# A change to a kernel

A Trainium2 kernel in raw Bass. Each change is traced through the code before it is run; then its result is given, and at the end why.

## The inputs

From the reference program:

~~~python
kernel_name = 'mk_vit_tower_d1_tok_img512_r4_4118a8'
~~~

The reference program's inputs, by name, type and shape:

~~~text
x: float32 [64, 3, 176, 208]
L0_tok_W: float32 [128, 768]
L0_tok_b: float32 [128]
L0_tok_cls_token: float32 [1, 1, 128]
L0_tok_pos_emb: float32 [1, 144, 1]
L0_attn_Wq: float32 [128, 128]
L0_attn_Wk: float32 [128, 128]
L0_attn_Wv: float32 [128, 128]
L0_attn_Wb: float32 [8, 128]
L0_attn_mixing: float32 [8, 128]
L0_attn_Wd: float32 [128, 128]
L0_attn_bd: float32 [128]
L0_ffn_gate_w: float32 [16, 128]
L0_ffn_expert_bias: float32 [16]
L0_ffn_shared_gate_up: float32 [256, 128]
L0_ffn_shared_down: float32 [128, 128]
L0_ffn_expert_gate_up: float32 [16, 256, 128]
L0_ffn_expert_down: float32 [16, 128, 128]
~~~

## The kernel

This version passes the check below. Parts that the changes do not touch are left out, as marked.

~~~python
from contextlib import ExitStack
import concourse.bass as bass
from concourse import mybir
F32 = mybir.dt.float32
F32R = mybir.dt.float32r
I32 = mybir.dt.int32
ALU = mybir.AluOpType
ACT = mybir.ActivationFunctionType
AX = mybir.AxisListType
D = 128
B = 64
NP = 143
L = NP + 1
T = B * L
PK = 6
IMG_LOAD = 2
H = 8
DH = D // H
PAIR = 2 * L
PAIRS = B // 2
HL = H * L
QT = HL // 128
SC = L // 2
TC = 512
TILES = T // TC
E = 16
NE = E + 1
TOPK = 3
EPS = 1e-5
LOWEST = -3.0e38
XN = 4
XC = 384
XT = XN * XC
XSTEPS = T // XT
def after(eng, sem, n):
    if not isinstance(n, int) or n > 0:
        eng.wait_ge(sem, n)
def norm_stage(nc, name, resid, xn, centre, mean_col, select, eye, eps, loads=()):
    N = 3
    Q = N * TC // 128
    STEPS = TILES // N
    with ExitStack() as ctx:
        def sb(what, shape, dt=F32):
            return ctx.enter_context(nc.sbuf_tensor(f"{name}_{what}", shape, dt))
        def sem(what):
            return ctx.enter_context(nc.semaphore(f"{name}_{what}"))
# ... lines 47 to 50 left out
        inv = sb("inv", [128, 128])
        inv_rows = sb("inv_rows", [128, 128])
        cen_ps = ctx.enter_context(nc.psum_tensor(f"{name}_cen_ps", [D, N, TC], F32))
        inv_ps = ctx.enter_context(nc.psum_tensor(f"{name}_inv_ps", [D, N, TC], F32))
        var_ps = ctx.enter_context(nc.psum_tensor(f"{name}_var_ps", [128, 512], F32))
        turn_ps = ctx.enter_context(nc.psum_tensor(f"{name}_turn_ps", [128, 512], F32))
        x_high, x_split, centred, squared = sem("x_high"), sem("x_split"), sem("centred"), sem("squared")
        var_ready, std_ready, inv_ready = sem("var_ready"), sem("std_ready"), sem("inv_ready")
        loaded = sem("loaded")
        turned, rows_ready, spread, normed = sem("turned"), sem("rows_ready"), sem("spread"), sem("normed")
        block = ctx.enter_context(nc.Block())
        def steps(eng, step):
            for i in range(2):
                step(i, i, False)
            with eng.Fori(1, STEPS // 2 - 1) as i:
                step(i * 2, 0, False)
                step(i * 2 + 1, 1, False)
            for i in range(STEPS - 2, STEPS):
                step(i, i % 2, i == STEPS - 1)
        @block.tensor
        def _(pe):
            def centring(i, k):
                pe.wait_ge(x_split, i * N + k + 1)
                after(pe, squared, (i - 1) * N + k + 1)
                pe.matmul(cen_ps[:, k, :], centre[:, :], x_hi[:, k, :], start=True, stop=False)
                pe.matmul(cen_ps[:, k, :], centre[:, :], x_lo[:, k, :], start=False, stop=True).then_inc(centred, 1)
            def step(i, par, last):
                after(pe, std_ready, i)
                for k in range(N):
                    pe.wait_ge(squared, i * N + k + 1)
                    for q in range(4 * k, 4 * k + 4):
                        mm = pe.matmul(var_ps[:, q:q + 1], sq[:, k, bass.ts(q % 4, 128)], mean_col[:, :],
                                       start=True, stop=True, skip_group_check=True)
                mm.then_inc(var_ready, 1)
                if not last:
                    centring(i + 1, 0)
                    centring(i + 1, 1)
                pe.wait_ge(inv_ready, i + 1)
                pe.transpose(turn_ps[:, 0:128], inv[:, :], eye[:, :]).then_inc(turned, 1)
                if not last:
                    centring(i + 1, 2)
                pe.wait_ge(rows_ready, i + 1)
                for k in range(N):
                    after(pe, normed, (i - 1) * N + k + 1)
                    for q in range(4 * k, 4 * k + 4):
                        mm = pe.matmul(inv_ps[:, k, bass.ts(q % 4, 128)], select[:, q, :], inv_rows[:, :],
                                       start=True, stop=True, skip_group_check=True)
                    mm.then_inc(spread, 1)
            for k in range(N):
                centring(0, k)
            steps(pe, step)
        @block.scalar
        def _(act):
            def step(i, par, last):
                for k in range(N):
                    act.wait_ge(centred, i * N + k + 1)
                    after(act, var_ready, i)
                    act.activation(sq[:, k, :], cen_ps[:, k, :], ACT.Square)
                    after(act, normed, (i - 2) * N + k + 1)
                    act.activation(cen[:, par, k, :], cen_ps[:, k, :], ACT.Copy).then_inc(squared, 1)
                act.wait_ge(var_ready, i + 1)
                after(act, inv_ready, i)
                act.activation(std[:, :], var_ps[:, 0:Q], ACT.Sqrt, bias=eps[:, 0:1]).then_inc(std_ready, 1)
            steps(act, step)
        @block.sync
        def _(sp):
            for dst, src in loads:
                sp.dma_start(dst, src).then_inc(loaded, 16)
            if loads:
                sp.wait_ge(loaded, 16 * len(loads))
        @block.gpsimd
        def _(pool):
            def low_parts(i):
                for k in range(N):
                    pool.wait_ge(x_high, i * N + k + 1)
                    pool.tensor_tensor(x_lo[:, k, :], resid[:, bass.ds(i * (N * TC) + k * TC, TC)],
                                       x_hi[:, k, :].bitcast(F32), ALU.subtract).then_inc(x_split, 1)
            low_parts(0)
            with pool.Fori(1, STEPS) as i:
                low_parts(i)
        @block.vector
        def _(dve):
            def high_parts(i):
                for k in range(N):
                    after(dve, centred, (i - 1) * N + k + 1)
                    dve.tensor_scalar(x_hi[:, k, :], resid[:, bass.ds(i * (N * TC) + k * TC, TC)], 1.0, None,
                                      ALU.mult).then_inc(x_high, 1)
            def step(i, par, last):
                dve.wait_ge(std_ready, i + 1)
                after(dve, turned, i)
                dve.reciprocal(inv[:, 0:Q], std[:, :]).then_inc(inv_ready, 1)
                dve.wait_ge(turned, i + 1)
                after(dve, spread, i * N)
                dve.tensor_copy(inv_rows[:, :], turn_ps[:, 0:128]).then_inc(rows_ready, 1)
                if not isinstance(i, int) or i < STEPS - 2:
                    high_parts(i + 2)
                for k in range(N):
                    dve.wait_ge(spread, i * N + k + 1)
                    dve.tensor_tensor(xn[:, bass.ds(i * (N * TC) + k * TC, TC)], cen[:, par, k, :],
                                      inv_ps[:, k, :], ALU.mult).then_inc(normed, 1)
            dve.memset(inv[:, Q:128], 0.0)
            high_parts(0)
            high_parts(1)
            steps(dve, step)
def tower(nc, xp, w_tok, cols, pos, wq, wk, wv_t, wd_t, gate_t, ebias, egu_t, ed_t, ident, centring, powers, out):
    LC = IMG_LOAD * NP
    outer = ExitStack()
    with outer:
        def sb(name, shape, dt=F32):
            return outer.enter_context(nc.sbuf_tensor(name, shape, dt))
        resid = sb("resid", [D, T])
        xn = sb("xn", [D, T])
        gu_hi = sb("gu_hi", [D, NE, 2 * D], F32R)
        gu_lo = sb("gu_lo", [D, NE, 2 * D], F32R)
        b_hi = sb("b_hi", [D, H, D], F32R)
        b_lo = sb("b_lo", [D, H, D], F32R)
        centre = sb("centre", [D, D], F32R)
        select = sb("select", [D, 12, D])
        mean_col = sb("mean_col", [D, 1])
        ones = sb("ones", [D, D])
        eps = sb("eps", [D, 1])
        eye = sb("eye", [D, D])
        wv_sb = sb("wv_sb", [D, D])
        wd_sb = sb("wd_sb", [D, D])
        gw_sb = sb("gw_sb", [D, E])
        eb_sb = sb("eb_sb", [128, E])
# ... lines 177 to 180 left out
        gates_dram = nc.dram_tensor("gates_dram", (XSTEPS, E, XT), F32, kind="Internal").ap()
        with ExitStack() as ctx:
            def sb2(name, shape, dt=F32):
                return ctx.enter_context(nc.sbuf_tensor(name, shape, dt))
            def sem(name):
                return ctx.enter_context(nc.semaphore(name))
# ... lines 187 to 193 left out
            emb_ps = ctx.enter_context(nc.psum_tensor("emb_ps", [D, 4, 512], F32))
            b_ps = ctx.enter_context(nc.psum_tensor("b_ps", [D, 2, 512], F32))
# ... lines 196 to 208 left out
            LOADS = B // IMG_LOAD
            @block.sync
            def _(sp):
                sp.dma_start(wt_sb[:, :, :], w_tok.rearrange("k p d -> p k d")).then_inc(wt_in, 16)
                sp.dma_start(col_sb[:, :], cols).then_inc(pos_in, 16)
                sp.dma_start(posb[:, :], pos.partition_broadcast(D)).then_inc(pos_in, 16)
                def load(i):
                    for s in range(4):
                        after(sp, mm_done, (i - 1) * 4 + s + 1)
                        sp.dma_start(patches[:, s, :, :],
                                     xp[bass.ds(i * 4 + s, 1)].rearrange("o p k n -> (o p) k n")).then_inc(load_in[s], 16)
                load(0)
                with sp.Fori(1, LOADS // 4) as i:
                    load(i)
            @block.scalar
            def _(act):
                act.dma_start(wq_sb[:, :], wq).then_inc(attn_in, 16)
                act.dma_start(wk_sb[:, :], wk).then_inc(attn_in, 16)
                act.dma_start(wv_sb[:, :], wv_t).then_inc(rest_in, 16)
                act.dma_start(wd_sb[:, :], wd_t).then_inc(rest_in, 16)
                act.dma_start(gw_sb[:, :], gate_t).then_inc(rest_in, 16)
                act.dma_start(eye[:, :], ident).then_inc(rest_in, 16)
                act.dma_start(centre_raw[:, :], centring).then_inc(rest_in, 16)
                act.dma_start(eb_sb[:, :], ebias.partition_broadcast(128)).then_inc(rest_in, 16)
                act.dma_start(pow_sb[:, :], powers).then_inc(rest_in, 16)
                for h in range(0, H, 4):
                    act.wait_ge(b_ready, h // 4 + 1)
                    act.activation(b_hi[:, h:h + 4, :], b_ps[:, h // 4, :].rearrange("p (a b) -> p a b", a=4),
                                   ACT.Copy).then_inc(b_high, 1)
                act.wait_ge(rest_in, 16 * 7)
                act.activation(centre[:, :], centre_raw[:, :], ACT.Copy)
                for q in range(12):
                    act.activation(select[:, q, :], eye[:, q:q + 1].broadcast_to([D, D]), ACT.Copy)
            @block.gpsimd
            def _(pool):
                pool.memset(mean_col[:, :], 1.0 / D)
                pool.memset(ones[:, :], 1.0)
                pool.memset(eps[:, :], EPS)
            @block.tensor
            def _(pe):
                for h in range(H):
                    pe.wait_ge(wkm_ready, h + 1)
                    mm = pe.matmul(b_ps[:, h // 4, bass.ts(h % 4, D)], wq_sb[:, :], wkm[:, h, :],
                                   start=True, stop=True, skip_group_check=True)
                    if h % 4 == 3:
                        mm.then_inc(b_ready, 1)
                pe.wait_ge(wt_in, 16)
                def step(i):
                    for s in range(4):
                        pe.wait_ge(load_in[s], i * 16 + 16)
                        after(pe, stored, (i - 1) * 4 + s + 1)
                        for k in range(PK):
                            mm = pe.matmul(emb_ps[:, s, 0:LC], wt_sb[:, k, :], patches[:, s, k, :],
                                           start=(k == 0), stop=(k == PK - 1))
                        mm.then_inc(mm_done, 1)
                step(0)
                with pe.Fori(1, LOADS // 4) as i:
                    step(i)
# ... lines 267 to 290 left out
        with ExitStack() as ctx:
            def sb3(name, shape, dt=F32):
                return ctx.enter_context(nc.sbuf_tensor(name, shape, dt))
            def sem(name):
                return ctx.enter_context(nc.semaphore(name))
# ... lines 296 to 306 left out
            ps = ctx.enter_context(nc.psum_tensor("attn_ps", [128, 8, 512], F32))
# ... lines 308 to 328 left out
            ORDER = [("s", 0, 0), ("s", 0, 1), ("s", 0, 2), ("y", 0), ("s", 1, 0), ("y", 1), ("y", 2), ("s", 1, 1),
# ... lines 330 to 332 left out
            Y_BY_VECTOR = [0, 1, 2, 3, 4, 6]
            ADD_AT = (0, 1)
            INVERT_AFTER = [("t", 0, 1), ("t", 0, 3)]
            T_BY_VECTOR = [(0, 0), (0, 1), (0, 3), (0, 5), (1, 1), (1, 3), (1, 5)]
# ... lines 337 to 356 left out
            def _(pool):
                def one_round(j, par):
                    if has(j, 0, PAIRS - 2):
                        low_part(j + 1)
                    if has(j, 0, PAIRS - 1):
                        for m in range(2):
                            pool.wait_ge(inv_ready, j * 2 + m + 1)
                            pool.tensor_tensor(probs[:, par, m, :, :], probs[:, par, m, :, :],
                                               inv_sum[:, par, m, :].unsqueeze(2).broadcast_to([128, QT, L]),
                                               ALU.mult).then_inc(probs_ready, 1)
                def low_part(j):
                    pool.wait_ge(x_high, j + 1)
                    pool.tensor_tensor(x_lo[:, :], x_st[:, :], x_hi[:, :].bitcast(F32),
                                       ALU.subtract).then_inc(split_done, 1)
                low_part(0)
                rounds(pool, one_round)
# ... lines 373 to 488 left out
            def _(dve):
                def copy_x(j):
                    src = xn[:, bass.ds(j * PAIR, PAIR)]
                    dve.tensor_scalar(x_st[:, :], src, 1.0, None, ALU.mult)
                    dve.tensor_scalar(x_hi[:, :], src, 1.0, None, ALU.mult).then_inc(x_high, 1)
                def store_v(j, par):
                    values = ps[0:SC, 6, :].rearrange("s (q j o c) -> s q j o c", q=4, j=4, o=2)
# ... lines 496 to 498 left out
                def add_output(j):
                    dve.wait_ge(o_ready, j + 1)
                    cols_ = resid[:, bass.ds(j * PAIR, PAIR)]
                    dve.scalar_tensor_tensor(cols_, ps[:, 7, 0:PAIR], col_sb[:, 2:3], cols_,
                                             ALU.add, ALU.add).then_inc(added, 1)
                def invert(j, par, m):
                    dve.wait_ge(exp_done, j * 2 + m + 1)
                    dve.reciprocal(inv_sum[:, par, m, :], row_sum[:, par, m, :]).then_inc(inv_ready, 1)
                def one_round(j, par):
                    if has(j, 0, PAIRS - 1):
# ... lines 509 to 514 left out
                    for what, *arg in ORDER:
                        if what == "s" and has(j, 0, PAIRS - 1):
# ... lines 517 to 520 left out
                            dve.tensor_reduce(neg_max[:, par, m, 3 * g:3 * g + 3],
                                              ps[:, 3 * m + g, 0:3 * L].rearrange("p (a l) -> p a l", a=3),
                                              AX.X, ALU.max, negate=True).then_inc(max_ready, 1)
                        store(dve, j, par, True, what, *arg)
                        if (what, *arg) in INVERT_AFTER and has(j, 0, PAIRS - 1):
# ... lines 526 to 534 left out
        down_hi = sb("down_hi", [D, NE, D], F32R)
        down_lo = sb("down_lo", [D, NE, D], F32R)
        raw = ExitStack()
        gu_raw = raw.enter_context(nc.sbuf_tensor("gu_raw", [D, NE, 2 * D], F32))
        down_raw = raw.enter_context(nc.sbuf_tensor("down_raw", [D, NE, D], F32))
        norm_stage(nc, "norm2", resid, xn, centre, mean_col, select, eye, eps,
                   [(gu_raw[:, :, :], egu_t), (down_raw[:, :, :], ed_t)])
        with ExitStack() as ctx:
            def sb4(name, shape, dt=F32):
                return ctx.enter_context(nc.sbuf_tensor(name, shape, dt))
            def sem(name):
                return ctx.enter_context(nc.semaphore(name))
            N = 3
            Q = N * TC // 128
            W = E + 8
            note = sb4("note", [D, 1])
            x_copy = sb4("x_copy", [D, N, TC])
# ... lines 552 to 557 left out
            counts = sb4("counts", [1, XSTEPS * Q * E])
            taken = sb4("taken", [1, XSTEPS, E])
# ... lines 560 to 567 left out
            tok_ps = ctx.enter_context(nc.psum_tensor("tok_ps", [128, 512], F32))
            gate_ps = ctx.enter_context(nc.psum_tensor("gate_ps", [E, N, TC], F32))
            count_ps = ctx.enter_context(nc.psum_tensor("count_ps", [128, 512], F32))
            count_ready = sem("count_ready")
            weights_high = sem("weights_high")
            x_copied = sem("x_copied")
            x_used = sem("x_used")
            aff_ready = sem("aff_ready")
            dve_step = sem("dve_step")
            gate_ready = sem("gate_ready")
            gate_turned = sem("gate_turned")
            gate_stored = sem("gate_stored")
            gate_out = sem("gate_out")
            counted = sem("counted")
            flagged = sem("flagged")
            block = ctx.enter_context(nc.Block())
            STEPS = TILES // N
            @block.tensor
            def _(pe):
                def logits(i):
                    after(pe, aff_ready, i)
                    for k in range(N):
                        pe.wait_ge(x_copied, i * N + k + 1)
                        for j in range(4):
                            mm = pe.matmul(tok_ps[:, bass.ts(4 * k + j, E)], x_copy[:, k, bass.ts(j, 128)], gw_sb[:, :],
                                           start=True, stop=True, skip_group_check=True)
                        mm.then_inc(x_used, 1)
                def turn_gates(i):
                    pe.wait_ge(gate_ready, i + 1)
                    pe.matmul(count_ps[0:1, 0:Q * E], ones[:, 0:1], chosen[:, :, :].rearrange("p q e -> p (q e)"),
                              start=True, stop=True).then_inc(count_ready, 1)
                    for k in range(N):
                        after(pe, gate_stored, (i - 1) * N + k + 1)
                        for j in range(4):
                            mm = pe.transpose(gate_ps[:, k, bass.ts(j, 128)], gate[:, 4 * k + j, :], eye[:, :])
                        mm.then_inc(gate_turned, 1)
                logits(0)
                logits(1)
                turn_gates(0)
                with pe.Fori(1, STEPS - 1) as i:
                    logits(i + 1)
                    turn_gates(i)
                turn_gates(STEPS - 1)
            @block.scalar
            def _(act):
                def affinities(i):
                    act.wait_ge(x_used, i * N + N)
                    after(act, gate_ready, i)
                    act.activation(aff[:, :, :], tok_ps[:, 0:Q * E].rearrange("p (q e) -> p q e", e=E),
                                   ACT.Sigmoid).then_inc(aff_ready, 1)
                def store_gates(i):
                    after(act, gate_out, i * 16)
                    for k in range(N):
                        act.wait_ge(gate_turned, i * N + k + 1)
                        act.activation(gate_t_sb[:, k, :], gate_ps[:, k, :], ACT.Identity).then_inc(gate_stored, 1)
                def copy_x(i):
                    after(act, x_used, i * N)
                    act.activation(note[:, :], eps[:, :], ACT.Copy)
                    for k in range(N):
                        act.activation(x_copy[:, k, :], xn[:, bass.ds(i * (N * TC) + k * TC, TC)],
                                       ACT.Copy).then_inc(x_copied, 1)
                copy_x(0)
                affinities(0)
                copy_x(1)
                affinities(1)
                copy_x(2)
                store_gates(0)
                with act.Fori(1, STEPS - 2) as i:
                    affinities(i + 1)
                    copy_x(i + 2)
                    store_gates(i)
                affinities(STEPS - 1)
                store_gates(STEPS - 2)
                store_gates(STEPS - 1)
            @block.gpsimd
            def _(pool):
                for e in range(NE):
                    pool.wait_ge(weights_high, e + 1)
                    pool.tensor_tensor(gu_lo[:, e, :], gu_raw[:, e, :], gu_hi[:, e, :].bitcast(F32), ALU.subtract)
                    pool.tensor_tensor(down_lo[:, e, :], down_raw[:, e, :], down_hi[:, e, :].bitcast(F32),
                                       ALU.subtract)
            @block.vector
            def _(dve):
                dve.memset(score[:, :, :], LOWEST)
                dve.memset(wanted[:, :, :], LOWEST).then_inc(dve_step, 1)
                for e in range(NE):
                    dve.tensor_scalar(gu_hi[:, e, :], gu_raw[:, e, :], 1.0, None, ALU.mult)
                    dve.tensor_scalar(down_hi[:, e, :], down_raw[:, e, :], 1.0, None,
                                      ALU.mult).then_inc(weights_high, 1)
                dve.wait_ge(dve_step, 1)
                CH = 8
                def keep_counts(i):
                    dve.wait_ge(count_ready, i + 1)
                    dve.tensor_scalar(counts[:, bass.ds(i * (Q * E), Q * E)],
                                      count_ps[0:1, 0:Q * E], 1.0, None, ALU.mult).then_inc(counted, 1)
                def step(i):
                    base = i * CH + 1
                    dve.wait_ge(aff_ready, i + 1)
                    dve.tensor_tensor(score[:, :, 0:E], aff[:, :, :],
                                      eb_sb[:, :].unsqueeze(1).broadcast_to([128, Q, E]), ALU.add).then_inc(dve_step, 1)
                    dve.wait_ge(dve_step, base + 1)
                    dve.memset(total_eps[:, :], 0.0)
                    for q in range(Q):
                        a = dve.max(top[:, q, :], score[:, q, 0:E])
                    a.then_inc(dve_step, 1)
                    dve.wait_ge(dve_step, base + 2)
                    dve.tensor_copy(wanted[:, :, 0:TOPK], top[:, :, 0:TOPK]).then_inc(dve_step, 1)
                    dve.wait_ge(dve_step, base + 3)
                    dve.memset(inv[:, :], 0.0)
                    for q in range(Q):
                        a = dve.match_replace(left[:, q, :], wanted[:, q, :], score[:, q, :], LOWEST)
                    a.then_inc(dve_step, 1)
                    if not isinstance(i, int) or i > 0:
                        keep_counts(i - 1)
                    dve.wait_ge(dve_step, base + 4)
                    dve.tensor_scalar(chosen[:, :, :], left[:, :, 0:E], LOWEST, None, ALU.is_le)
                    dve.scalar_tensor_tensor(picked[:, :, :], left[:, :, 0:E], LOWEST, aff[:, :, :],
                                             ALU.is_le, ALU.mult).then_inc(dve_step, 1)
                    dve.wait_ge(dve_step, base + 5)
                    dve.tensor_reduce(total[:, :], picked[:, :, :], AX.X, ALU.add).then_inc(dve_step, 1)
                    dve.wait_ge(dve_step, base + 6)
                    dve.tensor_scalar(total_eps[:, :], total[:, :], 1e-9, None, ALU.add).then_inc(dve_step, 1)
                    dve.wait_ge(dve_step, base + 7)
                    dve.reciprocal(inv[:, :], total_eps[:, :]).then_inc(dve_step, 1)
                    dve.wait_ge(dve_step, base + 8)
                    after(dve, gate_turned, i * N)
                    dve.tensor_tensor(gate[:, :, :], picked[:, :, :],
                                      inv[:, :].unsqueeze(2).broadcast_to([128, Q, E]), ALU.mult).then_inc(gate_ready, 1)
                step(0)
                with dve.Fori(1, STEPS) as i:
                    step(i)
                keep_counts(STEPS - 1)
                dve.wait_ge(counted, STEPS)
                dve.tensor_reduce(taken[:, :, :], counts[:, :].rearrange("o (s q e) -> o s e q", q=Q, e=E),
                                  AX.X, ALU.add).then_inc(flagged, 1)
                dve.wait_ge(flagged, 1)
                dve.scalar_tensor_tensor(bits[:, :, :], taken[:, :, :], 0.5,
                                         pow_sb[:, :].unsqueeze(1).broadcast_to([1, XSTEPS, E]),
                                         ALU.is_gt, ALU.mult).then_inc(flagged, 1)
                dve.wait_ge(flagged, 2)
                dve.tensor_reduce(bit_sum[:, :], bits[:, :, :], AX.X, ALU.add).then_inc(flagged, 1)
                dve.wait_ge(flagged, 3)
                dve.tensor_copy(active[:, :], bit_sum[:, :])
            @block.sync
            def _(sp):
                with sp.Fori(0, STEPS) as i:
                    sp.wait_ge(gate_stored, i * N + N)
                    sp.dma_start(gates_dram[bass.ds(i, 1)].rearrange("o e (k c) -> (o e) k c", k=N),
                                 gate_t_sb[:, :, :]).then_inc(gate_out, 16)
                sp.wait_ge(gate_out, STEPS * 16)
        raw.close()
        with ExitStack() as ctx:
            def sb5(name, shape, dt=F32):
                return ctx.enter_context(nc.sbuf_tensor(name, shape, dt))
            def sem(name):
                return ctx.enter_context(nc.semaphore(name))
# ... lines 724 to 734 left out
            g_ps = ctx.enter_context(nc.psum_tensor("g_ps", [D, 2, 512], F32))
            u_ps = ctx.enter_context(nc.psum_tensor("u_ps", [D, 2, 512], F32))
            acc_ps = ctx.enter_context(nc.psum_tensor("acc_ps", [D, XN, 512], F32))
# ... lines 738 to 753 left out
            block = ctx.enter_context(nc.Block())
            def over_steps(eng, eng_name, shared_unit, routed_unit, counters, closing=lambda i: None):
                used = eng.alloc_register(f"{eng_name}_used")
                def load_used(i):
# ... lines 758 to 790 left out
            def _(sp):
                routed = sp.alloc_register("sp_routed")
                buf = sp.alloc_register("sp_buf")
                sp.reg_mov(routed, 0)
                sp.reg_mov(buf, 0)
                def load_gates(i, e):
                    r, b = sp.snap(routed), sp.snap(buf)
                    sp.wait_ge(gates_free, r + 1)
                    for half in range(2):
                        part = bass.ts(half, XT // 2)
                        sp.wait_ge(gates_in[half], r * 16 + 16)
                        sp.dma_start(gates[:, bass.ds(b + half * (XT // 2), XT // 2)],
                                     gates_dram[bass.ds(i, 1), e - 1, part].partition_broadcast(D)
                                     ).then_inc(gates_in[half], 16)
                    sp.reg_sub(buf, XT, buf)
                over_steps(sp, "sp", lambda i: None, load_gates, [(routed, 0, 1)])
# ... lines 807 to 970 left out
def kernel(**inputs):
# ... lines 972 to 1000 left out
    for name, v in laid.items():
        arrays[name] = np.ascontiguousarray(v)
        args.append(nc.dram_tensor(name, arrays[name].shape, F32, kind="ExternalInput").ap())
    out = nc.dram_tensor("out", (D, T), F32, kind="ExternalOutput").ap()
# ... lines 1005 to 1008 left out
~~~

## The check

Each version is built for the chip and then run in the instruction-level simulator with its race detector on. The run must end, and the outputs must be finite and agree with the reference within bounds. A version can fail by a data race, a semaphore race, a deadlock, NaN or inf, wrong values, a read of memory that it has not written, or a refusal by the build. The simulator fills memory that was never written with NaN and refuses most reads of bytes that still belong to an earlier tile.

## Change 1, to the kernel above

~~~diff
--- before.py
+++ after.py
@@ -1,4 +1,5 @@
 from contextlib import ExitStack
+from types import SimpleNamespace
 import concourse.bass as bass
 from concourse import mybir
 F32 = mybir.dt.float32
@@ -35,7 +36,7 @@
 def after(eng, sem, n):
     if not isinstance(n, int) or n > 0:
         eng.wait_ge(sem, n)
-def norm_stage(nc, name, resid, xn, centre, mean_col, select, eye, eps, loads=()):
+def norm_stage(nc, name, resid, xn, centre, mean_col, select, eye, eps, beside=None):
     N = 3
     Q = N * TC // 128
     STEPS = TILES // N
@@ -51,13 +52,13 @@
         inv = sb("inv", [128, 128])
         inv_rows = sb("inv_rows", [128, 128])
         cen_ps = ctx.enter_context(nc.psum_tensor(f"{name}_cen_ps", [D, N, TC], F32))
-        inv_ps = ctx.enter_context(nc.psum_tensor(f"{name}_inv_ps", [D, N, TC], F32))
+        inv_ps = ctx.enter_context(nc.psum_tensor(f"{name}_inv_ps", [D, 2, TC], F32))
         var_ps = ctx.enter_context(nc.psum_tensor(f"{name}_var_ps", [128, 512], F32))
-        turn_ps = ctx.enter_context(nc.psum_tensor(f"{name}_turn_ps", [128, 512], F32))
         x_high, x_split, centred, squared = sem("x_high"), sem("x_split"), sem("centred"), sem("squared")
         var_ready, std_ready, inv_ready = sem("var_ready"), sem("std_ready"), sem("inv_ready")
-        loaded = sem("loaded")
         turned, rows_ready, spread, normed = sem("turned"), sem("rows_ready"), sem("spread"), sem("normed")
+        if beside:
+            beside = beside(ctx, normed)
         block = ctx.enter_context(nc.Block())
         def steps(eng, step):
             for i in range(2):
@@ -86,19 +87,28 @@
                     centring(i + 1, 0)
                     centring(i + 1, 1)
                 pe.wait_ge(inv_ready, i + 1)
-                pe.transpose(turn_ps[:, 0:128], inv[:, :], eye[:, :]).then_inc(turned, 1)
+                pe.transpose(var_ps[:, 128:256], inv[:, :], eye[:, :]).then_inc(turned, 1)
+                if beside:
+                    beside.pe(pe, i)
                 if not last:
                     centring(i + 1, 2)
                 pe.wait_ge(rows_ready, i + 1)
                 for k in range(N):
-                    after(pe, normed, (i - 1) * N + k + 1)
+                    after(pe, normed, (i - 1) * N + (k + 1 if k == 1 else 3 if k == 0 else 4))
                     for q in range(4 * k, 4 * k + 4):
-                        mm = pe.matmul(inv_ps[:, k, bass.ts(q % 4, 128)], select[:, q, :], inv_rows[:, :],
+                        mm = pe.matmul(inv_ps[:, k % 2, bass.ts(q % 4, 128)], select[:, q, :], inv_rows[:, :],
                                        start=True, stop=True, skip_group_check=True)
                     mm.then_inc(spread, 1)
+                    if beside:
+                        beside.pe_late(pe, i, k)
             for k in range(N):
                 centring(0, k)
             steps(pe, step)
+            if beside:
+                for i in (STEPS, STEPS + 1):
+                    beside.pe(pe, i)
+                    for k in range(N):
+                        beside.pe_late(pe, i, k)
         @block.scalar
         def _(act):
             def step(i, par, last):
@@ -111,13 +121,18 @@
                 act.wait_ge(var_ready, i + 1)
                 after(act, inv_ready, i)
                 act.activation(std[:, :], var_ps[:, 0:Q], ACT.Sqrt, bias=eps[:, 0:1]).then_inc(std_ready, 1)
+                if beside:
+                    beside.act(act, i)
+            if beside:
+                beside.act_start(act)
             steps(act, step)
-        @block.sync
-        def _(sp):
-            for dst, src in loads:
-                sp.dma_start(dst, src).then_inc(loaded, 16)
-            if loads:
-                sp.wait_ge(loaded, 16 * len(loads))
+            if beside:
+                for i in (STEPS, STEPS + 1):
+                    beside.act(act, i)
+        if beside:
+            @block.sync
+            def _(sp):
+                beside.sync(sp)
         @block.gpsimd
         def _(pool):
             def low_parts(i):
@@ -126,8 +141,12 @@
                     pool.tensor_tensor(x_lo[:, k, :], resid[:, bass.ds(i * (N * TC) + k * TC, TC)],
                                        x_hi[:, k, :].bitcast(F32), ALU.subtract).then_inc(x_split, 1)
             low_parts(0)
+            if beside:
+                beside.pool(pool, 0)
             with pool.Fori(1, STEPS) as i:
                 low_parts(i)
+                if beside:
+                    beside.pool(pool, i)
         @block.vector
         def _(dve):
             def high_parts(i):
@@ -136,22 +155,36 @@
                     dve.tensor_scalar(x_hi[:, k, :], resid[:, bass.ds(i * (N * TC) + k * TC, TC)], 1.0, None,
                                       ALU.mult).then_inc(x_high, 1)
             def step(i, par, last):
+                if beside:
+                    beside.dve_first(dve, i)
                 dve.wait_ge(std_ready, i + 1)
                 after(dve, turned, i)
                 dve.reciprocal(inv[:, 0:Q], std[:, :]).then_inc(inv_ready, 1)
                 dve.wait_ge(turned, i + 1)
                 after(dve, spread, i * N)
-                dve.tensor_copy(inv_rows[:, :], turn_ps[:, 0:128]).then_inc(rows_ready, 1)
+                dve.tensor_copy(inv_rows[:, :], var_ps[:, 128:256]).then_inc(rows_ready, 1)
                 if not isinstance(i, int) or i < STEPS - 2:
                     high_parts(i + 2)
+                if beside:
+                    beside.dve_second(dve, i)
                 for k in range(N):
                     dve.wait_ge(spread, i * N + k + 1)
                     dve.tensor_tensor(xn[:, bass.ds(i * (N * TC) + k * TC, TC)], cen[:, par, k, :],
-                                      inv_ps[:, k, :], ALU.mult).then_inc(normed, 1)
+                                      inv_ps[:, k % 2, :], ALU.mult).then_inc(normed, 1)
+                if beside:
+                    beside.dve_last(dve, i)
             dve.memset(inv[:, Q:128], 0.0)
             high_parts(0)
             high_parts(1)
+            if beside:
+                beside.dve_start(dve)
             steps(dve, step)
+            if beside:
+                for i in (STEPS, STEPS + 1):
+                    beside.dve_first(dve, i)
+                    beside.dve_second(dve, i)
+                    beside.dve_last(dve, i)
+                beside.dve_end(dve)
 def tower(nc, xp, w_tok, cols, pos, wq, wk, wv_t, wd_t, gate_t, ebias, egu_t, ed_t, ident, centring, powers, out):
     LC = IMG_LOAD * NP
     outer = ExitStack()
@@ -162,8 +195,6 @@
         xn = sb("xn", [D, T])
         gu_hi = sb("gu_hi", [D, NE, 2 * D], F32R)
         gu_lo = sb("gu_lo", [D, NE, 2 * D], F32R)
-        b_hi = sb("b_hi", [D, H, D], F32R)
-        b_lo = sb("b_lo", [D, H, D], F32R)
         centre = sb("centre", [D, D], F32R)
         select = sb("select", [D, 12, D])
         mean_col = sb("mean_col", [D, 1])
@@ -178,6 +209,9 @@
         wb4 = sb("wb4", [D, H])
         pow_sb = sb("pow_sb", [1, E])
         active = sb("active", [1, XSTEPS], I32)
+        until_attention = ExitStack()
+        b_hi = until_attention.enter_context(nc.sbuf_tensor("b_hi", [D, H, D], F32R))
+        b_lo = until_attention.enter_context(nc.sbuf_tensor("b_lo", [D, H, D], F32R))
         gates_dram = nc.dram_tensor("gates_dram", (XSTEPS, E, XT), F32, kind="Internal").ap()
         with ExitStack() as ctx:
             def sb2(name, shape, dt=F32):
@@ -532,14 +566,13 @@
                     store_y(dve, 0, h)
                 rounds(dve, one_round)
                 add_output(PAIRS - 1)
+        until_attention.close()
         down_hi = sb("down_hi", [D, NE, D], F32R)
         down_lo = sb("down_lo", [D, NE, D], F32R)
         raw = ExitStack()
         gu_raw = raw.enter_context(nc.sbuf_tensor("gu_raw", [D, NE, 2 * D], F32))
         down_raw = raw.enter_context(nc.sbuf_tensor("down_raw", [D, NE, D], F32))
-        norm_stage(nc, "norm2", resid, xn, centre, mean_col, select, eye, eps,
-                   [(gu_raw[:, :, :], egu_t), (down_raw[:, :, :], ed_t)])
-        with ExitStack() as ctx:
+        def route(ctx, normed):
             def sb4(name, shape, dt=F32):
                 return ctx.enter_context(nc.sbuf_tensor(name, shape, dt))
             def sem(name):
@@ -547,16 +580,18 @@
             N = 3
             Q = N * TC // 128
             W = E + 8
+            STEPS = TILES // N
+            CH = 8
+            x_copy = sb4("x_copy", [D, N, TC])
             note = sb4("note", [D, 1])
-            x_copy = sb4("x_copy", [D, N, TC])
+            start_note = sb4("route_start", [D, 1])
             aff = sb4("aff", [128, Q, E])
             score = sb4("score", [128, Q, W])
             top = sb4("top", [128, Q, 8])
             wanted = sb4("wanted", [128, Q, 8])
             left = sb4("left", [128, Q, W])
             chosen = sb4("chosen", [128, Q, E])
-            counts = sb4("counts", [1, XSTEPS * Q * E])
-            taken = sb4("taken", [1, XSTEPS, E])
+            counts = sb4("counts", [1, XSTEPS * E])
             bits = sb4("bits", [1, XSTEPS, E])
             bit_sum = sb4("bit_sum", [1, XSTEPS])
             picked = sb4("picked", [128, Q, E])
@@ -565,156 +600,148 @@
             inv = sb4("inv", [128, Q])
             gate = sb4("gate", [128, Q, E])
             gate_t_sb = sb4("gate_t_sb", [E, N, TC])
-            tok_ps = ctx.enter_context(nc.psum_tensor("tok_ps", [128, 512], F32))
-            gate_ps = ctx.enter_context(nc.psum_tensor("gate_ps", [E, N, TC], F32))
-            count_ps = ctx.enter_context(nc.psum_tensor("count_ps", [128, 512], F32))
-            count_ready = sem("count_ready")
-            weights_high = sem("weights_high")
+            gate_ps = ctx.enter_context(nc.psum_tensor("gate_ps", [E, TC], F32))
+            misc_ps = ctx.enter_context(nc.psum_tensor("misc_ps", [128, 512], F32))
+            tok_ps = misc_ps[:, 0:Q * E]
+            count_ps = misc_ps[0:1, Q * E:Q * E + E]
+            raw_in = sem("raw_in")
+            weight_high = sem("weight_high")
             x_copied = sem("x_copied")
             x_used = sem("x_used")
             aff_ready = sem("aff_ready")
             dve_step = sem("dve_step")
             gate_ready = sem("gate_ready")
+            count_ready = sem("count_ready")
+            counted = sem("counted")
+            flagged = sem("flagged")
             gate_turned = sem("gate_turned")
             gate_stored = sem("gate_stored")
             gate_out = sem("gate_out")
-            counted = sem("counted")
-            flagged = sem("flagged")
-            block = ctx.enter_context(nc.Block())
-            STEPS = TILES // N
-            @block.tensor
-            def _(pe):
-                def logits(i):
-                    after(pe, aff_ready, i)
-                    for k in range(N):
-                        pe.wait_ge(x_copied, i * N + k + 1)
-                        for j in range(4):
-                            mm = pe.matmul(tok_ps[:, bass.ts(4 * k + j, E)], x_copy[:, k, bass.ts(j, 128)], gw_sb[:, :],
-                                           start=True, stop=True, skip_group_check=True)
-                        mm.then_inc(x_used, 1)
-                def turn_gates(i):
-                    pe.wait_ge(gate_ready, i + 1)
-                    pe.matmul(count_ps[0:1, 0:Q * E], ones[:, 0:1], chosen[:, :, :].rearrange("p q e -> p (q e)"),
-                              start=True, stop=True).then_inc(count_ready, 1)
-                    for k in range(N):
-                        after(pe, gate_stored, (i - 1) * N + k + 1)
-                        for j in range(4):
-                            mm = pe.transpose(gate_ps[:, k, bass.ts(j, 128)], gate[:, 4 * k + j, :], eye[:, :])
-                        mm.then_inc(gate_turned, 1)
-                logits(0)
-                logits(1)
-                turn_gates(0)
-                with pe.Fori(1, STEPS - 1) as i:
-                    logits(i + 1)
-                    turn_gates(i)
-                turn_gates(STEPS - 1)
-            @block.scalar
-            def _(act):
-                def affinities(i):
-                    act.wait_ge(x_used, i * N + N)
-                    after(act, gate_ready, i)
-                    act.activation(aff[:, :, :], tok_ps[:, 0:Q * E].rearrange("p (q e) -> p q e", e=E),
-                                   ACT.Sigmoid).then_inc(aff_ready, 1)
-                def store_gates(i):
-                    after(act, gate_out, i * 16)
-                    for k in range(N):
-                        act.wait_ge(gate_turned, i * N + k + 1)
-                        act.activation(gate_t_sb[:, k, :], gate_ps[:, k, :], ACT.Identity).then_inc(gate_stored, 1)
-                def copy_x(i):
-                    after(act, x_used, i * N)
+            def within(i, lo):
+                return not isinstance(i, int) or 0 <= i - lo < STEPS
+            def pe_logits(pe, i):
+                if not within(i, 1):
+                    return
+                after(pe, counted, i - 1)
+                for k in range(N):
+                    pe.wait_ge(x_copied, (i - 1) * N + k + 1)
+                    for j in range(4):
+                        mm = pe.matmul(tok_ps[:, bass.ts(4 * k + j, E)], x_copy[:, k, bass.ts(j, 128)], gw_sb[:, :],
+                                       start=True, stop=True, skip_group_check=True)
+                    mm.then_inc(x_used, 1)
+            def pe_turn_gates(pe, i, k):
+                if not within(i, 2):
+                    return
+                if k == 0:
+                    pe.wait_ge(gate_ready, i - 1)
+                    after(pe, aff_ready, i if not isinstance(i, int) else min(i, STEPS))
+                    for q in range(Q):
+                        mm = pe.matmul(count_ps, ones[:, 0:1], chosen[:, q, :], start=(q == 0), stop=(q == Q - 1),
+                                       skip_group_check=True)
+                    mm.then_inc(count_ready, 1)
+                pe.wait_ge(gate_stored, (i - 2) * N + k + 1)
+                for j in range(4):
+                    mm = pe.transpose(gate_ps[:, bass.ts(j, 128)], gate[:, 4 * k + j, :], eye[:, :])
+                mm.then_inc(gate_turned, 1)
+            def act_start(act):
+                act.activation(note[:, :], eps[:, :], ACT.Copy).then_inc(gate_stored, 1)
+            def act_step(act, i):
+                if within(i, 1):
+                    act.wait_ge(normed, i * N)
+                    after(act, x_used, (i - 1) * N)
                     act.activation(note[:, :], eps[:, :], ACT.Copy)
                     for k in range(N):
-                        act.activation(x_copy[:, k, :], xn[:, bass.ds(i * (N * TC) + k * TC, TC)],
+                        act.activation(x_copy[:, k, :], xn[:, bass.ds((i - 1) * (N * TC) + k * TC, TC)],
                                        ACT.Copy).then_inc(x_copied, 1)
-                copy_x(0)
-                affinities(0)
-                copy_x(1)
-                affinities(1)
-                copy_x(2)
-                store_gates(0)
-                with act.Fori(1, STEPS - 2) as i:
-                    affinities(i + 1)
-                    copy_x(i + 2)
-                    store_gates(i)
-                affinities(STEPS - 1)
-                store_gates(STEPS - 2)
-                store_gates(STEPS - 1)
-            @block.gpsimd
-            def _(pool):
-                for e in range(NE):
-                    pool.wait_ge(weights_high, e + 1)
-                    pool.tensor_tensor(gu_lo[:, e, :], gu_raw[:, e, :], gu_hi[:, e, :].bitcast(F32), ALU.subtract)
-                    pool.tensor_tensor(down_lo[:, e, :], down_raw[:, e, :], down_hi[:, e, :].bitcast(F32),
-                                       ALU.subtract)
-            @block.vector
-            def _(dve):
-                dve.memset(score[:, :, :], LOWEST)
+                    act.wait_ge(x_used, i * N)
+                    after(act, gate_ready, i - 1)
+                    act.activation(aff[:, :, :], tok_ps.rearrange("p (q e) -> p q e", e=E),
+                                   ACT.Sigmoid).then_inc(aff_ready, 1)
+                if within(i, 2):
+                    act.wait_ge(gate_out, (i - 1) * 16)
+                    for k in range(N):
+                        act.wait_ge(gate_turned, (i - 2) * N + k + 1)
+                        act.activation(gate_t_sb[:, k, :], gate_ps[:, :], ACT.Identity).then_inc(gate_stored, 1)
+            def pool_step(pool, i):
+                if isinstance(i, int):
+                    pool.memset(start_note[:, :], 0.0).then_inc(gate_out, 16)
+                    pool.wait_ge(raw_in, 32)
+                for m in range(2 if isinstance(i, int) else 3):
+                    e = m if isinstance(i, int) else i * 3 - 1 + m
+                    for width, src, hi, lo in ((2 * D, gu_raw, gu_hi, gu_lo), (D, down_raw, down_hi, down_lo)):
+                        cols_ = bass.ds(e * width, width)
+                        src, hi, lo = (t[:, :, :].rearrange("d e c -> d (e c)")[:, cols_] for t in (src, hi, lo))
+                        pool.tensor_tensor(hi, src, ones[:, 0:1].broadcast_to([D, width]),
+                                           ALU.mult).then_inc(weight_high, 1)
+                        pool.wait_ge(weight_high, e * 2 + (1 if width == 2 * D else 2))
+                        pool.tensor_tensor(lo, src, hi.bitcast(F32), ALU.subtract)
+            def dve_start(dve):
+                dve.memset(score[:, :, :], LOWEST).then_inc(counted, 1)
                 dve.memset(wanted[:, :, :], LOWEST).then_inc(dve_step, 1)
-                for e in range(NE):
-                    dve.tensor_scalar(gu_hi[:, e, :], gu_raw[:, e, :], 1.0, None, ALU.mult)
-                    dve.tensor_scalar(down_hi[:, e, :], down_raw[:, e, :], 1.0, None,
-                                      ALU.mult).then_inc(weights_high, 1)
                 dve.wait_ge(dve_step, 1)
-                CH = 8
-                def keep_counts(i):
-                    dve.wait_ge(count_ready, i + 1)
-                    dve.tensor_scalar(counts[:, bass.ds(i * (Q * E), Q * E)],
-                                      count_ps[0:1, 0:Q * E], 1.0, None, ALU.mult).then_inc(counted, 1)
-                def step(i):
-                    base = i * CH + 1
-                    dve.wait_ge(aff_ready, i + 1)
-                    dve.tensor_tensor(score[:, :, 0:E], aff[:, :, :],
-                                      eb_sb[:, :].unsqueeze(1).broadcast_to([128, Q, E]), ALU.add).then_inc(dve_step, 1)
-                    dve.wait_ge(dve_step, base + 1)
-                    dve.memset(total_eps[:, :], 0.0)
-                    for q in range(Q):
-                        a = dve.max(top[:, q, :], score[:, q, 0:E])
-                    a.then_inc(dve_step, 1)
-                    dve.wait_ge(dve_step, base + 2)
-                    dve.tensor_copy(wanted[:, :, 0:TOPK], top[:, :, 0:TOPK]).then_inc(dve_step, 1)
-                    dve.wait_ge(dve_step, base + 3)
-                    dve.memset(inv[:, :], 0.0)
-                    for q in range(Q):
-                        a = dve.match_replace(left[:, q, :], wanted[:, q, :], score[:, q, :], LOWEST)
-                    a.then_inc(dve_step, 1)
-                    if not isinstance(i, int) or i > 0:
-                        keep_counts(i - 1)
-                    dve.wait_ge(dve_step, base + 4)
-                    dve.tensor_scalar(chosen[:, :, :], left[:, :, 0:E], LOWEST, None, ALU.is_le)
-                    dve.scalar_tensor_tensor(picked[:, :, :], left[:, :, 0:E], LOWEST, aff[:, :, :],
-                                             ALU.is_le, ALU.mult).then_inc(dve_step, 1)
-                    dve.wait_ge(dve_step, base + 5)
-                    dve.tensor_reduce(total[:, :], picked[:, :, :], AX.X, ALU.add).then_inc(dve_step, 1)
-                    dve.wait_ge(dve_step, base + 6)
-                    dve.tensor_scalar(total_eps[:, :], total[:, :], 1e-9, None, ALU.add).then_inc(dve_step, 1)
-                    dve.wait_ge(dve_step, base + 7)
-                    dve.reciprocal(inv[:, :], total_eps[:, :]).then_inc(dve_step, 1)
-                    dve.wait_ge(dve_step, base + 8)
-                    after(dve, gate_turned, i * N)
-                    dve.tensor_tensor(gate[:, :, :], picked[:, :, :],
-                                      inv[:, :].unsqueeze(2).broadcast_to([128, Q, E]), ALU.mult).then_inc(gate_ready, 1)
-                step(0)
-                with dve.Fori(1, STEPS) as i:
-                    step(i)
-                keep_counts(STEPS - 1)
-                dve.wait_ge(counted, STEPS)
-                dve.tensor_reduce(taken[:, :, :], counts[:, :].rearrange("o (s q e) -> o s e q", q=Q, e=E),
-                                  AX.X, ALU.add).then_inc(flagged, 1)
-                dve.wait_ge(flagged, 1)
-                dve.scalar_tensor_tensor(bits[:, :, :], taken[:, :, :], 0.5,
+            def dve_top(dve, i):
+                if not within(i, 2):
+                    return
+                base = (i - 2) * CH + 1
+                dve.wait_ge(aff_ready, i - 1)
+                dve.tensor_tensor(score[:, :, 0:E], aff[:, :, :],
+                                  eb_sb[:, :].unsqueeze(1).broadcast_to([128, Q, E]), ALU.add).then_inc(dve_step, 1)
+                dve.wait_ge(dve_step, base + 1)
+                dve.memset(total_eps[:, :], 0.0)
+                for q in range(Q):
+                    a = dve.max(top[:, q, :], score[:, q, 0:E])
+                a.then_inc(dve_step, 1)
+                dve.wait_ge(dve_step, base + 2)
+                dve.tensor_copy(wanted[:, :, 0:TOPK], top[:, :, 0:TOPK]).then_inc(dve_step, 1)
+            def dve_gates(dve, i):
+                if not within(i, 2):
+                    return
+                base = (i - 2) * CH + 1
+                dve.wait_ge(dve_step, base + 3)
+                dve.memset(inv[:, :], 0.0)
+                for q in range(Q):
+                    a = dve.match_replace(left[:, q, :], wanted[:, q, :], score[:, q, :], LOWEST)
+                a.then_inc(dve_step, 1)
+                dve.wait_ge(dve_step, base + 4)
+                dve.tensor_scalar(chosen[:, :, :], left[:, :, 0:E], LOWEST, None, ALU.is_le)
+                dve.scalar_tensor_tensor(picked[:, :, :], left[:, :, 0:E], LOWEST, aff[:, :, :],
+                                         ALU.is_le, ALU.mult).then_inc(dve_step, 1)
+                dve.wait_ge(dve_step, base + 5)
+                dve.tensor_reduce(total[:, :], picked[:, :, :], AX.X, ALU.add).then_inc(dve_step, 1)
+                dve.wait_ge(dve_step, base + 6)
+                dve.tensor_scalar(total_eps[:, :], total[:, :], 1e-9, None, ALU.add).then_inc(dve_step, 1)
+                dve.wait_ge(dve_step, base + 7)
+                dve.reciprocal(inv[:, :], total_eps[:, :]).then_inc(dve_step, 1)
+                dve.wait_ge(dve_step, base + 8)
+                dve.wait_ge(gate_stored, (i - 2) * N + 1)
+                dve.tensor_tensor(gate[:, :, :], picked[:, :, :],
+                                  inv[:, :].unsqueeze(2).broadcast_to([128, Q, E]), ALU.mult).then_inc(gate_ready, 1)
+            def dve_counts(dve, i):
+                if within(i, 2):
+                    dve.wait_ge(count_ready, i - 1)
+                    dve.tensor_scalar(counts[:, bass.ds((i - 2) * E, E)], count_ps, 1.0, None,
+                                      ALU.mult).then_inc(counted, 1)
+            def dve_flags(dve):
+                dve.wait_ge(counted, STEPS + 1)
+                dve.scalar_tensor_tensor(bits[:, :, :], counts[:, :].rearrange("o (s e) -> o s e", e=E), 0.5,
                                          pow_sb[:, :].unsqueeze(1).broadcast_to([1, XSTEPS, E]),
                                          ALU.is_gt, ALU.mult).then_inc(flagged, 1)
+                dve.wait_ge(flagged, 1)
+                dve.tensor_reduce(bit_sum[:, :], bits[:, :, :], AX.X, ALU.add).then_inc(flagged, 1)
                 dve.wait_ge(flagged, 2)
-                dve.tensor_reduce(bit_sum[:, :], bits[:, :, :], AX.X, ALU.add).then_inc(flagged, 1)
-                dve.wait_ge(flagged, 3)
                 dve.tensor_copy(active[:, :], bit_sum[:, :])
-            @block.sync
-            def _(sp):
+            def sync(sp):
+                sp.dma_start(gu_raw[:, :, :], egu_t).then_inc(raw_in, 16)
+                sp.dma_start(down_raw[:, :, :], ed_t).then_inc(raw_in, 16)
                 with sp.Fori(0, STEPS) as i:
-                    sp.wait_ge(gate_stored, i * N + N)
+                    sp.wait_ge(gate_stored, i * N + N + 1)
                     sp.dma_start(gates_dram[bass.ds(i, 1)].rearrange("o e (k c) -> (o e) k c", k=N),
                                  gate_t_sb[:, :, :]).then_inc(gate_out, 16)
-                sp.wait_ge(gate_out, STEPS * 16)
+                sp.wait_ge(gate_out, STEPS * 16 + 16)
+            return SimpleNamespace(pe=pe_logits, pe_late=pe_turn_gates, act_start=act_start, act=act_step,
+                                   pool=pool_step, dve_start=dve_start, dve_first=dve_top, dve_second=dve_gates,
+                                   dve_last=dve_counts, dve_end=dve_flags, sync=sync)
+        norm_stage(nc, "norm2", resid, xn, centre, mean_col, select, eye, eps, route)
         raw.close()
         with ExitStack() as ctx:
             def sb5(name, shape, dt=F32):
~~~

### Trace

1. The hunks in order:
 - Import `SimpleNamespace`; `loads` becomes `beside`.
 - `inv_ps` shrinks from 3 banks to 2; `turn_ps` goes, and its transpose moves to `var_ps[:, 128:256]`; semaphore `loaded` goes.
 - PE: new `normed` thresholds, slot `k % 2`, hooks `pe`, `pe_late`, tail trips 6 and 7.
 - ACT, SP, Pool and DVE: hooks. The DMA loads move to `sync`.
 - `b_hi`, `b_lo` move to `until_attention`, closed after attention.
 - The router block becomes `route`, one and two tile groups behind the norm. `tok_ps` and `count_ps` share `misc_ps`; `gate_ps` is one bank; counts accumulate over q; the hi parts of the weights move to Pool; `gate_out`, `gate_stored` and `counted` get starting increments.

2. Sizes. T = 9216, TILES = 18, N = 3, STEPS = 6, Q = 12, XSTEPS = 6. `steps` gives i = 0, 1, then Fori(1, 2) gives 2, 3, then 4, 5; the tails are 6, 7. `within(i, 1)` admits 1..6 and `within(i, 2)` admits 2..7: six groups each. Trips 2 and 3 are in both ranges.

3. PSUM space. cen 3, inv 2, var 1, gate 1, misc 1: 8 banks, exactly all.

4. SBUF in bytes per partition at the fused stage. resid and xn 73728; gu_hi and gu_lo 34816; centre 512, select 6144, ones, eye, wv, wd 2048; gw and eb 128; mean_col and eps 8; wb4, pow, active 120: 117504. Line 177 is unseen; `col_sb` with 19 columns would add 76. down_hi and down_lo 17408, raw 26112: about 161100. Norm: x_hi, x_lo, sq 18432, cen 12288, std 48, inv and inv_rows 1024: 31792, giving 192892 (shapes of lines 47 to 50 inferred from their use).
 Route: x_copy 6144, notes 8, aff 768, score 1152, top and wanted 768, left 1152, chosen 768, counts and bits 768, bit_sum 24, picked 768, three [128, 12] 144, gate 768, gate_t_sb 6144: 19376. Total about 212268. The limit is about 212,800. About 550 bytes remain, roughly 350 if small tensors round up to 32. It fits, narrowly; the 8192 of `b_hi` and `b_lo` had to go, and they are the newest outer tensors when closed.

5. Norm slots. k = 0 waits `normed` ≥ 3i (the last use of slot 0 was k = 2 of the step before). k = 1 waits 3(i−1)+2. k = 2 waits 3i+1, the k = 0 product of this step. At i = 0 this is 0 (skipped), −1 (skipped), 1. DVE's k = 0 product waits only `spread` 1, already issued. No cycle, and a bank is free before it is rewritten.

6. `var_ps` shared. Does the transpose meet ACT's Sqrt read? PE waits `inv_ready` i+1, which follows `std_ready` i+1. Does the next variance matmul meet DVE's copy? PE waited `rows_ready` i+1 before the spread matmuls. Each write is start=True or a transpose, so cleared bits lose nothing.

7. `misc_ps`: three engines in one bank. Logits(i) waits `counted` ≥ i−1; the count is 1 from `dve_start` plus one per `dve_counts`, so i = 3 needs 2, the copy made in trip 2. ACT's preceding Sigmoid read is covered too. At i = 2, `x_copied` ≥ 4 comes from a copy that ACT runs after Sigmoid(1) in a strict FIFO queue, and at i = 3.. the late half already waited `aff_ready`. The count matmuls in trip i wait `aff_ready` i, so Sigmoid(i) is done; trip 7 uses min = 6. The trip 7 count against DVE's trip 6 read: PE waits `gate_ready` 6, which DVE raises after `dve_counts(6)`. ACT's Sigmoid(i) against DVE's read in trip i−1: the chain is counted, logits, `x_used`. All pairs are separated.

8. Count group. 12 matmuls, start at q = 0, into columns 192:208 with nothing else in that bank between. The start clears bits only; the tok data has been consumed. The result is the per-expert sum over 12 q, equal to the former reduction. `counts` has 6·16 entries, and `counted` 7 = 1 + 6 guards the flags.

9. DVE chain. `base = (i − 2)·8 + 1`; increments per group: add, max, copy, replace, picked, reduce, eps, reciprocal = 8. Trip 2 waits 2, 3, 4, .. 9; trip 3 starts at base 9. The split between `dve_top` and `dve_gates` keeps the order. `score` memset is covered by `dve_step` 1, raised by the later `wanted` memset. `chosen` is rewritten in trip i after `dve_counts(i−1)` saw the PE read complete. `gate` waits `gate_stored` ≥ 3(i−2)+1, so all transposes of the previous group are stored. `aff` is rewritten after `gate_ready` i−1, which follows both readers.

10. Gate path. `gate_stored` starts at 1 from `act_start`. PE k = 0 in trip 2 needs 1; k = 1 needs 2, the store of k = 0; trip 3 k = 0 needs 4. The one bank alternates correctly. SP waits 3i+4: 4 first, 19 last = 1 + 18.

11. `gate_out`: is it a semaphore race, with Pool adding 16 and DMAs adding 16? ACT's trip 2 waits 16; DMA 0 needs `gate_stored` 4, which ACT raises after that wait, so only Pool can meet it. Trip 3 waits 32, met by DMA 0; DMA 1 needs `gate_stored` 7, later. The final 112 = 16 + 96. The Trainium skill's DMA page advises a dedicated semaphore that is 0 at first DMA use; here it holds 16. Yet the passing expert stage has SP wait `gates_in[half]` ≥ 16 before SP's own first load, so some starting 16 is raised outside that loop. Its source is not printed, which leaves a small doubt.

12. Deadlock search, trip 2. DVE: `dve_top` needs `aff_ready` 1 (ACT trip 1). Then std, reciprocal, rows copy; `high_parts(4)` waits `centred` up to 12, from PE `centring(3, 2)`, which sits behind logits(2). Logits(2) needs `x_copied` 4..6, which ACT makes before its `gate_ready` wait, after `normed` 6 from trip 1. So PE advances, DVE reaches `dve_gates(2)`, `gate_ready` 1 releases ACT's Sigmoid, `aff_ready` 2 releases PE's count. PE k = 2 needs `normed` 7, and DVE can make it after `spread` 7. ACT's stores follow each transpose. `dve_counts(2)` gets `count_ready` 1. Trip 1 has no gate part. Trip 7: no logits, and the rest closes with `gate_ready` 6.

13. Pool. Trip 0 does e = 0, 1; trips 1..5 do 3i−1..3i+1, that is 2..16: 17 experts. `weight_high` waits 2e+1, 2e+2 match its own increments, giving the wait that the Trainium skill's GPSIMD page wants where another core's bytes matter. `raw_in` 32 is the total of both loads. `ones` was written in an earlier block. All operands are SBUF, and Pool already wrote F32R `gu_lo`. `low_parts` waits only on `x_high`, so weight work merely delays it.

14. ACT reads xn group i−1 after `normed` ≥ 3i, when DVE has finished it, while DVE writes group i. `x_copy` is rewritten after `x_used` 3(i−1). The `gate_t_sb` rewrite follows the DMA that read it.

15. Weighing. No fault was reached. The riskiest new access is the `misc_ps` bank shared by PE, ACT and DVE, closed by `after(pe, counted, i - 1)` and `after(pe, aff_ready, ...)`. The remaining doubts are the narrow SBUF margin and the primed `gate_out`. The forecast is a pass.

Verdict before the run: it passes the check (chance of passing: 82 in 100).

### Result

The version passed the check.

## Why change 1 passed

A near version failed with a data race:

~~~text
PsumBankConflict: PSUM bank conflict (core 0): DVE READ(norm2_var_ps) and the earlier PE WRITE(norm2_var_ps) both use PSUM bank 6, partitions 0-31, and nothing orders them: the earlier instruction is PE instruction #4131 and engine DVE is only synchronized with PE instructions through #4120.
Prior Instruction I-2840 :  PE Matmult out=[dt.float32@norm2_var_ps_set+416:[[512, 128], [1, 16]]] in=[dt.float32@gw_sb_set:[[16, 128], [1, 16]], dt.float32@x_copy_set+1280:[[1536, 128], [1, 128]]] start_tensor_calc=True stop_tensor_calc=True tile_size=(128, 128) tile_position=(0, 0) 
[cut]
~~~

From that version to this one (the hunks that bear on the fault; 3 others are left out):

~~~diff
--- before.py
+++ after.py
@@ -53,5 +53,5 @@
         inv_rows = sb("inv_rows", [128, 128])
         cen_ps = ctx.enter_context(nc.psum_tensor(f"{name}_cen_ps", [D, N, TC], F32))
-        inv_ps = ctx.enter_context(nc.psum_tensor(f"{name}_inv_ps", [D, N, TC], F32))
+        inv_ps = ctx.enter_context(nc.psum_tensor(f"{name}_inv_ps", [D, 2, TC], F32))
         var_ps = ctx.enter_context(nc.psum_tensor(f"{name}_var_ps", [128, 512], F32))
         x_high, x_split, centred, squared = sem("x_high"), sem("x_split"), sem("centred"), sem("squared")
@@ -59,5 +59,5 @@
         turned, rows_ready, spread, normed = sem("turned"), sem("rows_ready"), sem("spread"), sem("normed")
         if beside:
-            beside = beside(ctx, var_ps, normed)
+            beside = beside(ctx, normed)
         block = ctx.enter_context(nc.Block())
         def steps(eng, step):
@@ -95,7 +95,7 @@
                 pe.wait_ge(rows_ready, i + 1)
                 for k in range(N):
-                    after(pe, normed, (i - 1) * N + k + 1)
+                    after(pe, normed, (i - 1) * N + (k + 1 if k == 1 else 3 if k == 0 else 4))
                     for q in range(4 * k, 4 * k + 4):
-                        mm = pe.matmul(inv_ps[:, k, bass.ts(q % 4, 128)], select[:, q, :], inv_rows[:, :],
+                        mm = pe.matmul(inv_ps[:, k % 2, bass.ts(q % 4, 128)], select[:, q, :], inv_rows[:, :],
                                        start=True, stop=True, skip_group_check=True)
                     mm.then_inc(spread, 1)
@@ -171,5 +171,5 @@
                     dve.wait_ge(spread, i * N + k + 1)
                     dve.tensor_tensor(xn[:, bass.ds(i * (N * TC) + k * TC, TC)], cen[:, par, k, :],
-                                      inv_ps[:, k, :], ALU.mult).then_inc(normed, 1)
+                                      inv_ps[:, k % 2, :], ALU.mult).then_inc(normed, 1)
                 if beside:
                     beside.dve_last(dve, i)
@@ -573,5 +573,5 @@
         gu_raw = raw.enter_context(nc.sbuf_tensor("gu_raw", [D, NE, 2 * D], F32))
         down_raw = raw.enter_context(nc.sbuf_tensor("down_raw", [D, NE, D], F32))
-        def route(ctx, misc_ps, normed):
+        def route(ctx, normed):
             def sb4(name, shape, dt=F32):
                 return ctx.enter_context(nc.sbuf_tensor(name, shape, dt))
@@ -602,6 +602,7 @@
             gate_t_sb = sb4("gate_t_sb", [E, N, TC])
             gate_ps = ctx.enter_context(nc.psum_tensor("gate_ps", [E, TC], F32))
-            tok_ps = misc_ps[:, 256:256 + Q * E]
-            count_ps = misc_ps[0:1, 256 + Q * E:256 + Q * E + E]
+            misc_ps = ctx.enter_context(nc.psum_tensor("misc_ps", [128, 512], F32))
+            tok_ps = misc_ps[:, 0:Q * E]
+            count_ps = misc_ps[0:1, Q * E:Q * E + E]
             raw_in = sem("raw_in")
             weight_high = sem("weight_high")
@@ -622,5 +623,5 @@
                 if not within(i, 1):
                     return
-                after(pe, aff_ready, i - 1)
+                after(pe, counted, i - 1)
                 for k in range(N):
                     pe.wait_ge(x_copied, (i - 1) * N + k + 1)
~~~

The fragile place is the router's PSUM bank. PE runs `beside.pe(pe, i)` directly after raising `turned`, and `turned` is the signal that lets DVE start `dve.tensor_copy(inv_rows[:, :], var_ps[:, 128:256])`. Nothing makes `pe_logits` wait for that copy. The passing version is safe because `misc_ps = ctx.enter_context(nc.psum_tensor("misc_ps", [128, 512], F32))` gives the logits their own bank. Two-slot `inv_ps` pays for it: 3 + 2 + 1 + 1 + 1 = 8 banks.

The near version had `tok_ps = misc_ps[:, 256:256 + Q * E]` inside `var_ps`. Column 416 = 256 + 10·16, and `x_copy` offset 1280 = 2·512 + 2·128, so the writer is the logits matmul of k = 2, j = 2, the eleventh of twelve. DVE was synchronized through #4120, and 4131 − 4120 = 11. The transpose is therefore likely #4120, and the `inv_rows` copy the likely DVE read; the message does not name it.

The rule comes from the message and the Trainium skill's PSUM page: two engines in one bank and quadrant must be ordered even at disjoint columns. Inside the new bank, `after(pe, counted, i - 1)` orders logits after DVE's read of `count_ps`. The near version waited there on `aff_ready`, which does not cover that read; no run shows that second conflict (not run).

The trace in hindsight. The forecast was right. Step 7 decided it together with steps 3 and 6: eight banks, `var_ps` shared only by accesses that handshakes order, and the PE, ACT and DVE uses of `misc_ps` each separated. The trace closed the sharing inside `misc_ps`, but did not say that logits directly after `turned` need a bank apart from `var_ps`; the near run shows that. Step 4 rested on left-out lines for the norm buffers and `col_sb`; the build settles that the space fits. Step 11 leaned on an unseen source of `gates_in`; the pass shows that the checker accepts the primed `gate_out`, and leaves the chip unsettled.

To carry over. When work of another stage is slotted between a PE write that signals an engine and that engine's read, check whether the new matmuls write the same PSUM bank, even at other columns. Inside one block, each pair of engines sharing the bank and quadrant needs a wait that covers the other's actual access, or a separate bank.
